# A change to a kernel

A Trainium2 kernel in raw Bass. Each change is traced through the code before it is run; then its result is given, and at the end why.

## The inputs

The reference program's inputs, by name, type and shape:

~~~text
x: float32 [32, 64, 512]
ctx_4096: float32 [32, 64, 512]
L0_xattn_Wq: float32 [64, 64]
L0_xattn_bq: float32 [64]
L0_xattn_Wk: float32 [64, 64]
L0_xattn_bk: float32 [64]
L0_xattn_Wv: float32 [64, 64]
L0_xattn_bv: float32 [64]
L0_xattn_Wo: float32 [64, 64]
L0_xattn_bo: float32 [64]
L0_ffn_w_gate: float32 [1376, 512]
L0_ffn_w_up: float32 [1376, 512]
L0_ffn_w_down: float32 [512, 1376]
L0_ffn_s_gate: float32 [1]
L0_ffn_s_up: float32 [1]
L0_ffn_s_down: float32 [1]
L1_xattn_Wq: float32 [512, 64]
L1_xattn_Wk: float32 [512, 64]
L1_xattn_Wv: float32 [512, 64]
L1_xattn_Wo: float32 [64, 512]
L1_xattn_bo: float32 [64]
L1_xattn_g: float32 [1, 64, 1]
L1_ffn_W: float32 [512, 512]
L1_ffn_b: float32 [512]
L1_ffn_A: float32 [512, 32]
L1_ffn_Bmat: float32 [32, 512]
L1_ffn_LiMEs: float32 [8, 32]
~~~

## The kernel

This version passes the check below. Parts that the changes do not touch are left out, as marked.

~~~python
import math
from contextlib import ExitStack
import concourse.bass as bass
from concourse import mybir
from concourse.alu_op_type import AluOpType as ALU
F32, F16, BF16 = mybir.dt.float32, mybir.dt.float16, mybir.dt.bfloat16
ACT = mybir.ActivationFunctionType
X = mybir.AxisListType.X
P = 128
D = 64
L = 512
HEADS = L // D
NC = L // P
BATCHES = 32
TILES = BATCHES * D // P
HALF = (slice(0, D), slice(D, P))
FF = 1376
# ... lines 18 to 21 left out
ROUND = 12582912.0
SQRT7 = math.sqrt(7.0)
W_SCALE = 64.0
LN_SCALE = 24
KEYS_CTX = 16 * (TILES // 2)
RING = 3
# ... lines 28 to 31 left out
def chunk(ap, c, n=P):
    return ap[:, c * n:(c + 1) * n]
def exists(i, n):
    return not isinstance(i, int) or 0 <= i < n
def wait(eng, sem, value):
    if not isinstance(value, int) or value > 0:
        eng.wait_ge(sem, value)
class Shared:
    pass
class Scope:
    def __init__(self, nc, ctx, tag):
        self.nc, self.ctx, self.tag = nc, ctx, tag
    def sb(self, name, shape, dt=F32):
        return self.ctx.enter_context(self.nc.sbuf_tensor(f"{self.tag}_{name}", shape, dt))
    def ps(self, name, shape, dt=F32):
        return self.ctx.enter_context(self.nc.psum_tensor(f"{self.tag}_{name}", shape, dt))
    def sem(self, name):
        return self.ctx.enter_context(self.nc.semaphore(f"{self.tag}_{name}"))
    def block(self):
        return self.ctx.enter_context(self.nc.Block())
def row_rstd(k, n, start):
    r = k.rs
    def on_vector(dve):
        start(dve)
        dve.tensor_scalar(r.v[:, :], k.mv[:, :, 1], EPS, None, ALU.add).then_inc(r.v_ok, 1)
# ... lines 57 to 61 left out
        dve.tensor_scalar(r.t[:, :], r.t[:, :], -0.5, 1.5, ALU.mult, ALU.add).then_inc(r.t_ok, 1)
        dve.wait_ge(r.t_ok, 3 * n + 3)
        dve.tensor_tensor(k.rstd[:, :], r.y[:, :], r.t[:, :], ALU.mult).then_inc(r.rstd_ok, 1)
        dve.wait_ge(r.rstd_ok, n + 1)
    def on_scalar(act):
        act.wait_ge(r.v_ok, n + 1)
        act.activation(r.ln[:, :], r.v[:, :], ACT.Ln).then_inc(r.ln_ok, 1)
# ... lines 69 to 209 stand in the diff
        rows = min(2 * P, FF - j * P)
        if rows < 2 * P:
            return u // PAIRS, [(j, rows)], src[j * P:FF, :]
        return u // PAIRS, [(j, P), (j + 1, P)], src[j * P:(j + 2) * P, :].rearrange("(c p) d -> p c d", p=P)
    c = u - 2 * PAIRS
    return 2, [(c, P)], a["wd"][c * P:(c + 1) * P, :]
def unit_room(k, u):
    buf = k.ring[:, u % RING, :]
    if u >= 2 * PAIRS:
        return buf
    if u % PAIRS == PAIRS - 1:
        return buf[0:FF - (FFC - 1) * P, 0:L]
    return buf[:, 0:2 * L]
def load_unit(sp, a, k, u):
    n, blocks, src = unit_of(a, u)
    room = unit_room(k, u)
    if len(blocks) == 2:
        room = room.rearrange("p (c d) -> p c d", d=L)
    sp.dma_start(room, src).then_inc(k.unit_in[u % RING], 16)
# ... lines 229 to 249 left out
def later_rows(pool, k, row_ok, n):
    bm, parts = k.late.bm, k.bm_parts
    if n == 0:
        pool.wait_ge(k.b_in, 16 * (2 + k.n_late - k.n_weights))
        pool.tensor_scalar(bm[:, :], bm[:, :], 16.0 / RANK * W_SCALE, None, ALU.mult).then_inc(row_ok, 1)
        pool.wait_ge(row_ok, 1)
        pool.tensor_scalar(k.g8[:, :], k.g8[:, :], math.sqrt(D), None, ALU.mult).then_inc(row_ok, 1)
    elif n == 1:
        pool.wait_ge(row_ok, 2)
        pool.tensor_copy(parts[:, :], bm[:, :]).then_inc(row_ok, 1)
    elif n == 2:
        pool.wait_ge(row_ok, 3)
        for g in (1, 3):
            pool.wait_ge(row_ok, 3 + g // 2)
            r = slice(g * RANK, (g + 1) * RANK)
            pool.tensor_tensor(parts[r, :], bm[r, :], parts[r, :], ALU.subtract).then_inc(row_ok, 1)
def later_weights(pool, k, scaled_ok, whi_ok, wlo_ok, w_in, n):
# ... lines 267 to 271 left out
    if n % 2 == 0:
# ... lines 273 to 278 left out
        pool.tensor_scalar(hi, w, 1.0, 0.0, ALU.mult, ALU.add).then_inc(whi_ok, 1)
    else:
        pool.wait_ge(whi_ok, o + 1)
        pool.tensor_tensor(lo, w, hi, ALU.subtract).then_inc(wlo_ok, 1)
def key_side(nc, a, k):
    with ExitStack() as ctx:
        s = Scope(nc, ctx, "keys")
        cf, c_in = k.cf, k.ctx_in
# ... lines 287 to 293 left out
        eT = [s.sb(f"eT{b}", [P, NC, L]) for b in range(2)]
# ... lines 295 to 299 left out
        psK = [s.ps(f"psK{i}", [P, 2, 512]) for i in range(2)]
        psT = [s.ps(f"psT{b}", [P, 512]) for b in range(2)]
        psG = s.ps("psG", [P, 512])
        psM = s.ps("psM", [P, 512])
        (hi_ok, lo_ok, c_ps, cT_ok, k_ps, mk_ok, ek_ok, t_ps, eT_act, eT_dve, g_ps, gT_ok, m_ps, rl_ok,
         M_ok) = (s.sem(n) for n in (
             "hi_ok lo_ok c_ps cT_ok k_ps mk_ok ek_ok t_ps eT_act eT_dve g_ps gT_ok m_ps rl_ok M_ok").split())
# ... lines 307 to 312 stand in the diff
            return range(3 * t, min(3 * t + 3, UNITS))
        def casts_at(t):
            first = 2 * (t - CAST)
            if t < CAST:
                return range(0)
# ... lines 318 to 324 left out
        def loads_of(u):
            return 16 * (u // RING + 1)
        def recast(v):
            return (UNITS - v % RING + RING - 1) // RING * 16 + 16 * (v // RING + 1)
        nat = a["ctx"].rearrange("(t b) d l -> t (b d) l", b=2)
        @block.sync
        def _(sp):
            xv = a["x"].rearrange("(t b) d l -> (b d) t l", b=2)
            def context(t):
                sp.wait_ge(lo_ok, t - 1)
                sp.wait_ge(c_ps, t - 1)
                sp.dma_start(cf[t % 2][:, :], nat[t]).then_inc(c_in[t % 2], 16)
# ... lines 337 to 341 left out
            def again(v):
                if v < RING:
                    summed(UNITS - RING + (v - UNITS) % RING)
                else:
                    sp.wait_ge(cast_ok, v - RING + 1)
                n, blocks, src = unit_of(a, v)
# ... lines 348 to 350 left out
                sp.dma_start(room, src).then_inc(k.unit_in[v % RING], 16)
            def turn(v):
                n, blocks, src = unit_of(a, v)
                sp.wait_ge(cast_ok, v + 1)
                for m, (j, rows) in enumerate(blocks):
                    if n == 2:
                        sp.dma_start_transpose(k.wdT[:, :, j * P:(j + 1) * P], st[v % 2][:, :]).then_inc(turn_in[v % 2], 16)
                    else:
# ... lines 359 to 368 stand in the diff
                        k.x_in[t - 4], 16)
                for u in sums_at(t + 1):
                    summed(u - RING)
                    load_unit(sp, a, k, u)
                if t == CAST - 1:
                    for v in range(RING):
                        again(v)
                for v in casts_at(t):
# ... lines 377 to 382 stand in the diff
        def _(pool):
            def high(t):
                pool.wait_ge(c_in[t % 2], 16 * (t // 2) + 16)
                wait(pool, k_ps, NC * (t - 1))
                pool.tensor_scalar(cs_hi[t % 2][:, :], cf[t % 2][:, :], 1.0, 0.0, ALU.mult, ALU.add).then_inc(hi_ok, 1)
            def ternary(v):
                n, blocks, src = unit_of(a, v)
                w = FF if n == 2 else L * len(blocks)
                r = k.ring[:, v % RING, 0:w]
                pool.wait_ge(k.unit_in[v % RING], recast(v))
                pool.tensor_scalar(r, r, k.winv[:, n:n + 1], ROUND, ALU.mult, ALU.add).then_inc(round_ok, 1)
                pool.wait_ge(round_ok, v + 1)
                pool.tensor_scalar(r, r, ROUND + 1.0, ROUND - 1.0, ALU.min, ALU.max).then_inc(clip_ok, 1)
# ... lines 396 to 401 stand in the diff
                pool.memset(st[p][:, FF:FFC * P], 0.0).then_inc(pad_ok, 1)
            for t in range(TILES):
                if t + 2 < TILES:
                    high(t + 2)
                for v in casts_at(t):
                    if v == 0:
# ... lines 408 to 411 left out
        def _(dve):
            def low(t):
                dve.wait_ge(hi_ok, t + 1)
                wait(dve, k_ps, NC * (t - 1))
                dve.tensor_tensor(cs_lo[t % 2][:, :], cf[t % 2][:, :], cs_hi[t % 2][:, :], ALU.subtract).then_inc(lo_ok, 1)
            def keys_max(t, c):
                dve.wait_ge(k_ps, NC * t + c + 1)
                wait(dve, ek_ok, 2 * NC * (t - 1) + 2 * c + 2)
                dve.tensor_reduce(mk[:, c, :], psK[c % 2][:, :, :], X, ALU.max, negate=True).then_inc(mk_ok, 1)
            def turned(t, j, b):
                dve.wait_ge(t_ps, 2 * NC * t + 2 * j + b + 1)
                wait(dve, g_ps, NC * (t - 1) + j + 1)
                dve.tensor_copy(eT[b][:, j, :], psT[b][:, :]).then_inc(eT_dve, 1)
# ... lines 425 to 428 left out
            def matrix(t):
                dve.wait_ge(rl_ok, t + 1)
                dve.wait_ge(m_ps, t + 1)
                dve.tensor_tensor(k.M[:, 2 * t:2 * t + 2, :, :], psM[:, :].rearrange("p (c b d) -> p b c d", b=2, d=D),
                                  rl[t % 2][:, :, :].unsqueeze(3).broadcast_to([P, 2, NC, D]), ALU.mult).then_inc(M_ok, 1)
            def magnitudes(u):
                dve.wait_ge(k.unit_in[u % RING], loads_of(u))
                n, blocks, src = unit_of(a, u)
                room = unit_room(k, u)
                dve.tensor_reduce(k.wabs[0:room.shape[0], n, u % PAIRS:u % PAIRS + 1], room, X, ALU.add,
                                  apply_absolute_value=True).then_inc(wa_dve, 1)
            def stats(u):
                if u % 4 == 0:
                    dve.wait_ge(k.x_in[u // 4], 16)
                wait(dve, mv_ok, u)
# ... lines 444 to 449 stand in the diff
                dve.wait_ge(inv_ok, 1)
# ... lines 451 to 460 stand in the diff
                        keys_max(t + 1 + (c + 1) // NC, (c + 1) % NC)
                    if t < TILES:
                        if c == NC - 1:
                            turned(t, c, 0)
# ... lines 465 to 470 stand in the diff
                        matrix(t - 1)
                    if c == 3:
                        for u in sums_at(t):
                            if u % 3 == 2:
                                magnitudes(u)
                    if c == 0 and t == CAST - 1:
                        dve.wait_ge(wa_act, UNITS - UNITS // 3)
                        dve.wait_ge(wa_dve, UNITS // 3)
                        dve.tensor_reduce(asum[:, :], k.wabs[:, :, :], X, ALU.add).then_inc(sum_ok, 1)
# ... lines 480 to 486 left out
        def _(act):
            def transposed(t):
                act.wait_ge(c_ps, t + 1)
                wait(act, g_ps, NC * (t - 1))
                act.activation(cT[t % 2][:, :, :].rearrange("p a b -> p (a b)"), psM[:, :], ACT.Copy).then_inc(cT_ok, 1)
            def exponentials(t, c):
                act.wait_ge(mk_ok, NC * t + c + 1)
                wait(act, t_ps, 2 * NC * (t - 1))
                wait(act, rl_ok, t - 1)
                for b in range(2):
                    act.activation(ek[t % 2][b][:, c, :], psK[c % 2][:, b, :], ACT.Exp, bias=mk[:, c, b:b + 1],
                                   accum_out=le[t % 2][:, b, c:c + 1]).then_inc(ek_ok, 1)
            def magnitudes(u):
                act.wait_ge(k.unit_in[u % RING], loads_of(u))
                n, blocks, src = unit_of(a, u)
                room = unit_room(k, u)
                rows = room.shape[0]
# ... lines 504 to 509 stand in the diff
                    transposed(0)
            for t in range(TILES + 1):
                for c in range(NC):
                    if t < TILES and c < NC - 1:
                        act.wait_ge(t_ps, 2 * NC * t + 2 * c + 1)
                        wait(act, g_ps, NC * (t - 1) + c + 1)
                        act.activation(eT[0][:, c, :], psT[0][:, :], ACT.Copy).then_inc(eT_act, 1)
                    if t + 1 + (c + 1) // NC < TILES:
                        exponentials(t + 1 + (c + 1) // NC, (c + 1) % NC)
                    if c == 0 and t > 0:
                        act.wait_ge(g_ps, NC * t)
                        wait(act, m_ps, t - 1)
                        act.activation(gT[:, :], psG[:, :], ACT.Copy).then_inc(gT_ok, 1)
# ... lines 523 to 529 left out
        def _(pe):
            def context(t):
                pe.wait_ge(lo_ok, t + 1)
                wait(pe, M_ok, t - 2)
                for c in range(NC):
                    mm = pe.transpose(chunk(psM, c), chunk(cf[t % 2], c), k.ident[:, :])
                mm.then_inc(c_ps, 1)
            def keys(t, c):
                pe.wait_ge(lo_ok, t + 1)
                wait(pe, ek_ok, 2 * NC * t + 2 * c - 2)
                products = ((k.wk_hi, cs_hi[t % 2]), (k.wk_hi, cs_lo[t % 2]), (k.wk_lo, cs_hi[t % 2]))
                for n, (w, x) in enumerate(products):
                    for b in range(2):
                        mm = pe.matmul(psK[c % 2][:, b, :], w[HALF[b], c * P:(c + 1) * P], x[HALF[b], :],
                                       start=n == 0, stop=n == 2)
                mm.then_inc(k_ps, 1)
            def turn(t, j, b):
# ... lines 547 to 551 left out
                for c in range(NC):
                    mm = pe.transpose(chunk(psT[b], c), chunk(ek[t % 2][b][:, c, :], j), k.ident[:, :])
                mm.then_inc(t_ps, 1)
            def gather(t, j):
# ... lines 556 to 561 left out
                for b in range(2):
                    mm = pe.matmul(psG[HALF[b], :], cT[t % 2][:, j, b * D:(b + 1) * D], eT[b][:, j, :], start=j == 0,
                                   stop=j == NC - 1)
                mm.then_inc(g_ps, 1)
            def matrix(t):
                pe.wait_ge(gT_ok, t + 1)
                pe.wait_ge(cT_ok, min(t + 3, TILES))
                wait(pe, M_ok, t)
                for n in range(HEADS):
# ... lines 571 to 580 stand in the diff
                        keys(t + 1 + (c + 1) // NC, (c + 1) % NC)
                    if t < TILES:
                        turn(t, c, 0)
                        turn(t, c, 1)
# ... lines 585 to 588 left out
                    if c == 1 and t + 1 < TILES:
                        if t == CAST:
                            pe.wait_ge(inv_ok, 1)
                        context(t + 1)
                    if c == 2 and t > 0:
                        matrix(t - 1)
                    if c == 3 and t == CAST - 1:
                        pe.wait_ge(sum_ok, 1)
                        pe.wait_ge(M_ok, t)
                        pe.matmul(psM[:, 0:3], k.ones32[:, :], asum[:, :], start=True, stop=True).then_inc(sum_ps, 1)
def load_context0(sp, a, k, i):
    nat = a["ctx"].rearrange("(t b) d l -> t (b d) l", b=2)
    sp.dma_start(k.ctx_n[i % 2][:, :], nat[i]).then_inc(k.ctx_in[i % 2], 16)
def attention0(nc, a, k):
    with ExitStack() as ctx:
        s = Scope(nc, ctx, "att0")
# ... lines 605 to 610 left out
        ctx_n, ctx_in = k.ctx_n, k.ctx_in
# ... lines 612 to 626 left out
        psV = s.ps("psV", [P, 2, 512])
        psWO = s.ps("psWO", [P, 2, 512])
        (nmean_ok, xn_ok, qk_ps, qk_ok, v_ps, v_ok, s_ps, mx_ok, sh_ok, ex_ok, sm_ok, rs_ok, pn_ok, w_ps, wp_ok, o_ps, x_ok,
         st_ok, mv_ok, ab_ok, row_ok, scaled_ok, whi_ok, wlo_ok, w_in) = (s.sem(n) for n in (
# ... lines 631 to 633 left out
        block = s.block()
# ... lines 635 to 637 left out
        def _(sp):
            ctx.enter_context(nc.allow_non_contiguous_dma(reason="256 numbers"))
            def turn(o):
                sp.wait_ge(wlo_ok, o + 1)
                sp.dma_start_transpose(k.WT_hi[:, :, o * P:(o + 1) * P], late.w_hi[o % 2][:, :]).then_inc(w_in, 16)
                sp.dma_start_transpose(k.WT_lo[:, :, o * P:(o + 1) * P], late.w_lo[o % 2][:, :]).then_inc(w_in, 16)
            load_context0(sp, a, k, 0)
            load_context0(sp, a, k, 1)
            for i in range(TILES):
                if i >= 2:
                    sp.wait_ge(v_ps, i - 1)
                    load_context0(sp, a, k, i)
                for n in range(i * late_each, min(i * late_each + late_each, len(loads))):
                    dst, src = loads[n]
                    sp.dma_start(dst, src).then_inc(k.late_in if n < k.n_weights else k.b_in, 16)
                if i >= W_STEP + 3 and (i - W_STEP - 3) % 2 == 0 and (i - W_STEP - 3) // 2 < NC:
                    turn((i - W_STEP - 3) // 2)
            sp.wait_ge(w_in, 32 * NC)
            sp.wait_ge(k.b_in, 16 * (2 + k.n_late - k.n_weights))
            sp.wait_ge(k.late_in, 16 * k.n_weights)
        @block.gpsimd
        def _(pool):
# ... lines 660 to 666 left out
            for i in range(TILES):
                if i == ROW_STEP + 3:
                    pool.wait_ge(row_ok, 5)
# ... lines 670 to 672 left out
                wait(pool, w_ps, i)
# ... lines 674 to 681 left out
        def _(dve):
# ... lines 683 to 688 left out
            def shifted(i):
                s4 = psS[:, :, 0:NC * D].rearrange("p r (c e) -> p r c e", e=D)
                dve.wait_ge(s_ps, i + 1)
                dve.tensor_reduce(mx[:, :, :], s4, X, ALU.max).then_inc(mx_ok, 1)
                dve.wait_ge(mx_ok, i + 1)
                wait(dve, ex_ok, i)
                dve.tensor_tensor(sh[:, :, :, :], s4, mx[:, :, :].unsqueeze(3).broadcast_to([P, 2, NC, D]),
                                  ALU.subtract).then_inc(sh_ok, 1)
            def sums(i):
                dve.wait_ge(ex_ok, i + 1)
                dve.tensor_reduce(sm[:, :, :], ex[:, :, :, :], X, ALU.add).then_inc(sm_ok, 1)
# ... lines 700 to 702 left out
            def result(t):
                dve.wait_ge(o_ps, t + 1)
                dve.scalar_tensor_tensor(out=k.x[:, t, :].rearrange("p (r n) -> p r n", r=2),
                                         in0=psWO[:, :, NC * D:2 * NC * D], scalar=k.bo2[:, :],
                                         in1=k.x[:, t, :].rearrange("p (r n) -> p r n", r=2),
                                         op0=ALU.add, op1=ALU.add).then_inc(x_ok, 1)
# ... lines 709 to 720 left out
        def _(act):
            def heads(i):
                act.wait_ge(qk_ps, i + 1)
                wait(act, s_ps, i)
                act.activation(qk[:, :, :, :, :].rearrange("p b m c d -> p (b m c d)"),
                               psQK[:, :, :].rearrange("p b n -> p (b n)"), ACT.Copy).then_inc(qk_ok, 1)
            def values(i):
                act.wait_ge(v_ps, i + 1)
                wait(act, o_ps, i - 2)
                act.activation(v[i % 3][:, :, :, :].rearrange("p b c d -> p b (c d)"), psV[:, :, 0:NC * D], ACT.Identity,
                               bias=k.bv2[:, :]).then_inc(v_ok, 1)
            def projected(t):
                act.wait_ge(w_ps, t + 1)
                wait(act, o_ps, t)
                act.activation(wp[:, :, :, :].rearrange("p b c d -> p b (c d)"), psWO[:, :, 0:NC * D],
                               ACT.Copy).then_inc(wp_ok, 1)
# ... lines 737 to 760 left out
        def _(pe):
            def projections(i):
# ... lines 763 to 766 left out
                pe.wait_ge(ctx_in[i % 2], KEYS_CTX + 16 * (i // 2) + 16)
# ... lines 768 to 824 left out
def feed_forward(nc, a, k):
    with ExitStack() as ctx:
# ... lines 827 to 845 left out
        psG = [s.ps(f"psG{i}", [P, 512]) for i in range(3)]
# ... lines 847 to 856 left out
        block = s.block()
        NB = len(FFB)
        @block.sync
        def _(sp):
            def turn_x(i):
                sp.wait_ge(xq_ok, i + 1)
                wait(sp, u_ps, NB * (i - 1))
                sp.dma_start_transpose(xT[i % 2][:, :, :], xq[i % 2][:, :]).then_inc(xT_in[i % 2], 16)
            def turn_h(i):
                sp.wait_ge(hq_ok, i + 1)
                wait(sp, d_ps, i - 1)
                sp.dma_start_transpose(hT[i % 2][:, :, :], hq[i % 2][:, :]).then_inc(hT_in[i % 2], 16)
            turn_x(0)
            turn_x(1)
            for i in range(TILES):
                if i + 2 < TILES:
                    turn_x(i + 2)
                turn_h(i)
        @block.gpsimd
        def _(pool):
            for i in range(TILES):
                pool.wait_ge(qs_ok, i + 1)
                wait(pool, hq_ok, i - 1)
                pool.tensor_scalar(hr[i % 2], h[i % 2], qs[i % 2][:, :], ROUND, ALU.mult, ALU.add).then_inc(hr_ok, 1)
        @block.vector
        def _(dve):
# ... lines 883 to 959 left out
        def _(act):
            def gate(i, n):
                w = FFB[n][1] - FFB[n][0]
                act.wait_ge(g_ps, NB * i + n + 1)
                act.activation(r1[n][:, 0:w], psG[n][:, 0:w], ACT.Relu, scale=k.sg[:, i:i + 1]).then_inc(r1_ok, 1)
                act.wait_ge(r1_ok, NB * i + n + 1)
                wait(act, h_ok, NB * (i - 1) + n + 1)
                act.activation(r2[n][:, 0:w], r1[n][:, 0:w], ACT.Square).then_inc(r2_ok, 1)
            def rounded(i):
                act.wait_ge(hr_ok, i + 1)
                wait(act, hT_in[i % 2], 16 * (i // 2))
                act.activation(hq[i % 2][:, 0:FF], hr[i % 2], ACT.Identity, bias=k.m_minus[:, :]).then_inc(hq_ok, 1)
            act_x(act)
            act.wait_ge(pad_ok, 2)
            act.wait_ge(sc_ok, 7)
            for i in range(TILES + 1):
                for n in range(NB):
                    if i < TILES:
                        gate(i, n)
                if i > 0:
                    rounded(i - 1)
        @block.tensor
        def _(pe):
# ... lines 983 to 1008 left out
def query_side(nc, a, k):
    with ExitStack() as ctx:
# ... lines 1011 to 1029 left out
        psQ = [s.ps(f"psQ{i}", [P, 2, 512]) for i in range(2)]
# ... lines 1031 to 1038 left out
        block = s.block()
# ... lines 1040 to 1046 left out
        def _(dve):
# ... lines 1048 to 1095 left out
        def _(pool):
# ... lines 1097 to 1126 left out
        def _(act):
# ... lines 1128 to 1174 left out
        def _(pe):
# ... lines 1176 to 1189 left out
            def fold(g):
                pe.wait_ge(mT_ok, g + 1)
                for b in range(2):
                    rows = slice(32 * b, 32 * b + 32)
# ... lines 1194 to 1234 left out
def projection(nc, a, k):
    with ExitStack() as ctx:
# ... lines 1237 to 1246 left out
        block = s.block()
        @block.sync
        def _(sp):
            for i in range(TILES):
                sp.wait_ge(xhi_ok, i + 1)
                sp.wait_ge(xlo_ok, i + 1)
                wait(sp, h_ps, i - 2)
                sp.dma_start_transpose(x_T[i % 3][:, :, :], x_n[i % 3][:, :, :].rearrange("p a b -> p (a b)")).then_inc(
                    xT_in[i % 3], 16)
        @block.gpsimd
        def _(pool):
            for i in range(TILES):
                pool.wait_ge(xs_ok, i + 1)
                pool.tensor_tensor(k.x[:, i, :], k.x[:, i, :], k.b_full[:, :], ALU.add).then_inc(b_ok, 1)
        @block.scalar
        def _(act):
            def high(i):
                act.wait_ge(xs_ok, i + 1)
                wait(act, xT_in[i % 3], 16 * (i // 3))
                act.activation(x_n[i % 3][:, 0, :], x_s[i % 2][:, :], ACT.Copy).then_inc(xhi_ok, 1)
            act_x(act)
            high(0)
            high(1)
            for i in range(TILES):
                if i + 2 < TILES:
                    high(i + 2)
                act.wait_ge(z_ps, i + 1)
                act.activation(k.zT[:, i, :], psZ[i % 2][:, 0:P], ACT.Copy, scale=1.0 / W_SCALE).then_inc(z_ok, 1)
        @block.vector
        def _(dve):
# ... lines 1277 to 1291 left out
            for i in range(TILES):
# ... lines 1293 to 1300 left out
                dve.scalar_tensor_tensor(out=k.x[:, i, :], in0=psH[i % 2][:, :], scalar=1.0 / W_SCALE, in1=k.x[:, i, :],
                                         op0=ALU.mult, op1=ALU.add).then_inc(x_ok, 1)
        @block.tensor
        def _(pe):
            for i in range(TILES):
                p = i % 2
                hi = [x_T[i % 3][:, c, :] for c in range(NC)]
                lo = [x_T[i % 3][:, NC + c, :] for c in range(NC)]
                pe.wait_ge(xT_in[i % 3], 16 * (i // 3) + 16)
                wait(pe, z_ok, i - 1)
                parts = ((k.A_hi, hi), (k.A_lo, hi), (k.A_hi, lo))
                for m, (w, xT) in enumerate(parts):
                    for c in range(NC):
                        mm = pe.matmul(psZ[p][:, 0:P], w[:, c, :], xT[c], start=m == 0 and c == 0,
                                       stop=m == 2 and c == NC - 1)
                mm.then_inc(z_ps, 1)
                wait(pe, x_ok, i - 1)
                wait(pe, hs_ok, i - 1)
                parts = ((hi, k.WT_hi), (hi, k.WT_lo), (lo, k.WT_hi))
                for m, (xT, w) in enumerate(parts):
                    for c in range(NC):
                        mm = pe.matmul(psH[p][:, :], xT[c], w[:, c, :], start=m == 0 and c == 0,
                                       stop=m == 2 and c == NC - 1)
                mm.then_inc(h_ps, 1)
def experts(nc, a, k):
    TE = [P, TILES, EXPERTS]
    with ExitStack() as ctx:
# ... lines 1328 to 1345 left out
        a_ps, lnk, act_ok, p_ps, zp_ok, zs_ok, z_fin, d_ps, o_ok = (
            s.sem(n) for n in "a_ps lnk act_ok p_ps zp_ok zs_ok z_fin d_ps o_ok".split())
        wT_ps, wT_ok, done_v = (s.sem(n) for n in ("wT_ps", "wT_ok", "done_v"))
        store = k.store
        block = s.block()
# ... lines 1351 to 1354 left out
        def _(dve):
# ... lines 1356 to 1404 left out
            for q in range(4):
                dve.tensor_copy(wT[:, q, :].rearrange("p (n two) -> p n two", two=2),
                                w4[:, q].broadcast_to([P, D, 2])).then_inc(wT_ok, 1)
            def tiles(buf, q):
                return buf[:, :].rearrange("p (g q n) -> p q g n", q=4, n=P)[:, q]
            def product(q):
                dve.wait_ge(p_ps, q + 1)
                dve.tensor_tensor(tiles(zp, q), psP[:, q, :].rearrange("p (g n) -> p g n", n=P), k.zT[:, q:TILES:4, :],
                                  ALU.mult).then_inc(zp_ok, 1)
            product(0)
            for q in range(4):
# ... lines 1416 to 1418 left out
                dve.tensor_tensor(tiles(zs, q)[D:P], tiles(zp, q)[D:P], tiles(zs, q)[D:P], ALU.subtract).then_inc(z_fin, 1)
                for n in range(4 * q, 4 * q + 4):
                    dve.wait_ge(d_ps, n + 1)
                    t = order[n]
                    dve.scalar_tensor_tensor(out=k.x[:, t, :], in0=psD[n % 4][:, :], scalar=1.0 / W_SCALE,
                                             in1=k.x[:, t, :], op0=ALU.mult, op1=ALU.add).then_inc(o_ok, 1)
        @block.scalar
        def _(act):
            act.wait_ge(done_v, 3)
            act.activation(e[:, :, :], lg[:, :, :], ACT.Exp).then_inc(act_ok, 1)
            act.wait_ge(done_v, 4)
            act.activation(w[:, :, :], u[:, :, :], ACT.Exp, scale=-2.0).then_inc(act_ok, 1)
            for q in range(4):
                act.wait_ge(zp_ok, q + 1)
                act.activation(zs[:, :].rearrange("p (g q n) -> p q g n", q=4, n=P)[:, q],
                               zp[:, :].rearrange("p (g q n) -> p q g n", q=4, n=P)[:, q], ACT.Copy).then_inc(zs_ok, 1)
        @block.sync
        def _(sp):
            for n, t in enumerate(order):
                sp.wait_ge(o_ok, n + 1)
                sp.dma_start(out[t], k.x[:, t, :]).then_inc(store, 16)
            sp.wait_ge(store, 16 * TILES)
        @block.tensor
        def _(pe):
# ... lines 1443 to 1447 left out
            pe.transpose(psB[0:2, 0:P], mx2[:, :], k.ident[:, :]).then_inc(a_ps, 1)
# ... lines 1449 to 1462 left out
            for n, t in enumerate(order):
# ... lines 1464 to 1466 left out
                pe.matmul(psD[n % 4][:, :], chunk(zs, t), k.bm_parts[:, :], start=True, stop=True).then_inc(d_ps, 1)
def program(nc, a):
    with ExitStack() as ctx:
# ... lines 1470 to 1476 left out
        k.rs.v_ok, k.rs.ln_ok, k.rs.y_ok, k.rs.t_ok, k.rs.rstd_ok = (
            s.sem("rs_" + n) for n in ("v_ok", "ln_ok", "y_ok", "t_ok", "rstd_ok"))
        k.xabs = s.sb("xabs", [P, TILES])
        k.ident = s.sb("ident", [P, P])
        k.ident16 = s.sb("ident16", [P, P], BF16)
        k.ones = s.sb("ones", [P, P], BF16)
        k.ones32 = s.sb("ones32", [P, P])
        k.ind = s.sb("ind", [P, L], BF16)
        k.blk = s.sb("blk", [P, P])
        k.odd = s.sb("odd", [P, 1])
        k.m_minus = s.sb("m_minus", [P, 1])
        k.half_ln = s.sb("half_ln", [P, 1])
        k.bias_rows = s.sb("bias_rows", [P, L], BF16)
        k.b_full = s.sb("b_full", [P, L])
        k.bv2, k.bo2, k.bo1, k.g8 = (s.sb(n, [P, 1]) for n in ("bv2", "bo2", "bo1", "g8"))
        k.wT0 = s.sb("wT0", [P, 4, D])
        k.wq_hi, k.wq_lo, k.wk_hi, k.wk_lo = (s.sb(n, [P, L], F16) for n in ("wq_hi", "wq_lo", "wk_hi", "wk_lo"))
        k.wv_wo = s.sb("wv_wo", [P, HEADS, P])
# ... lines 1495 to 1500 left out
        k.wabs = s.sb("wabs", [P, 3, PAIRS])
        k.wmean, k.winv = (s.sb(n, [P, 3]) for n in ("wmean", "winv"))
        k.ring = s.sb("ring", [P, RING, FF])
# ... lines 1504 to 1507 left out
        k.unit_in = [s.sem(f"unit_in{n}") for n in range(RING)]
        k.x_in = [s.sem(f"x_in{n}") for n in range(4)]
        k.store = s.sem("store")
        k.late_in = s.sem("late_in")
        k.b_in = s.sem("b_in")
        k.ctx_in = [s.sem(f"ctx_in{p}") for p in range(2)]
        with ExitStack() as ctx_m:
            m = Scope(nc, ctx_m, "all")
            k.M = m.sb("M", [P, BATCHES, NC, D])
            with ExitStack() as ctx_w:
                w = Scope(nc, ctx_w, "all")
                k.wgT = w.sb("wgT", [P, NC, FF], BF16)
                k.wuT = w.sb("wuT", [P, NC, FF], BF16)
                k.wdT = w.sb("wdT", [P, FFC, L], BF16)
# ... lines 1522 to 1528 stand in the diff
            query_side(nc, a, k)
        k.zT = s.sb("zT", [P, TILES, P])
        k.Hs = s.sb("Hs", [P, TILES, EXPERTS])
        projection(nc, a, k)
        experts(nc, a, k)
_INS = dict(x="x", ctx_4096="ctx", L0_xattn_Wq="Wq0", L0_xattn_bq="bq0", L0_xattn_Wk="Wk0", L0_xattn_bk="bk0",
            L0_xattn_Wv="Wv0", L0_xattn_bv="bv0", L0_xattn_Wo="Wo0", L0_xattn_bo="bo0", L0_ffn_w_gate="wg",
            L0_ffn_w_up="wu", L0_ffn_w_down="wd", L0_ffn_s_gate="sg", L0_ffn_s_up="su", L0_ffn_s_down="sd",
            L1_xattn_Wq="Wq1", L1_xattn_Wk="Wk1", L1_xattn_Wv="Wv1", L1_xattn_Wo="Wo1", L1_xattn_bo="bo1",
# ... lines 1538 to 1553 left out
~~~

## The check

Each version is built for the chip and then run in the instruction-level simulator with its race detector on. The run must end, and the outputs must be finite and agree with the reference within bounds. A version can fail by a data race, a semaphore race, a deadlock, NaN or inf, wrong values, a read of memory that it has not written, or a refusal by the build. The simulator fills memory that was never written with NaN and refuses most reads of bytes that still belong to an earlier tile.

## Change 1, to the kernel above

~~~diff
--- before.py
+++ after.py
@@ -69,141 +69,6 @@
         act.wait_ge(r.ln_ok, n + 1)
         act.activation(r.y[:, :], r.ln[:, :], ACT.Exp, scale=-0.5).then_inc(r.y_ok, 1)
     return on_vector, on_scalar
-def prepare(nc, a, k):
-    with ExitStack() as ctx:
-        s = Scope(nc, ctx, "prep")
-        wdup = s.sb("wdup", [P, 2, NC, P])
-        wo1 = s.sb("wo1", [D, L])
-        wv1 = s.sb("wv1", [P, NC, D])
-        wo1T = s.sb("wo1T", [P, NC, D])
-        w_two = s.sb("w_two", [P, 4, D])
-        brow = s.sb("brow", [1, 2, D])
-        part = s.sb("part", [1, 2, D], BF16)
-        rest = s.sb("rest", [1, 2, D])
-        psK, psQ, psO, psW = (s.ps("ps" + n, [P, 512]) for n in "KQOW")
-        psV = [s.ps(f"psV{r}", [P, 512]) for r in range(2)]
-        zero_ok, ident_ok, const_ok, k_in, q_in, vo_in, two_in, t_ps, hi_ok, oT_ok, row_ok = (
-            s.sem(n) for n in "zero_ok ident_ok const_ok k_in q_in vo_in two_in t_ps hi_ok oT_ok row_ok".split())
-        K_TURNED, O_TURNED, Q_TURNED, TWO_TURNED, PRODUCT = 1, 2, 3, 4, 5
-        block = s.block()
-        nat = a["ctx"].rearrange("(t b) d l -> t (b d) l", b=2)
-        @block.sync
-        def _(sp):
-            for h in range(2):
-                sp.dma_start(wdup[:, 1, :, h * D:(h + 1) * D], a["Wk1"].rearrange("(c p) d -> p c d", p=P)).then_inc(k_in, 16)
-            sp.dma_start(k.cf[0][:, :], nat[0]).then_inc(k.ctx_in[0], 16)
-            sp.dma_start(wv1[:, :, :], a["Wv1"].rearrange("(c p) d -> p c d", p=P)).then_inc(vo_in, 16)
-            sp.dma_start(wo1[:, :], a["Wo1"]).then_inc(vo_in, 16)
-            for h in range(2):
-                sp.dma_start(wdup[:, 0, :, h * D:(h + 1) * D], a["Wq1"].rearrange("(c p) d -> p c d", p=P)).then_inc(q_in, 16)
-            sp.dma_start(k.cf[1][:, :], nat[1]).then_inc(k.ctx_in[1], 16)
-            for u in range(RING):
-                load_unit(sp, a, k, u)
-        @block.scalar
-        def _(act):
-            act.dma_start(brow[0:1, 0, :], a["bq0"].unsqueeze(0)).then_inc(k.b_in, 16)
-            act.dma_start(brow[0:1, 1, :], a["bk0"].unsqueeze(0)).then_inc(k.b_in, 16)
-            for n, w in enumerate((a["Wq0"], a["Wk0"], a["Wv0"], a["Wo0"])):
-                for h in range(2):
-                    act.dma_start(w_two[HALF[h], n, :], w).then_inc(two_in, 16)
-            for h in range(2):
-                act.dma_start(k.bv2[HALF[h], :], a["bv0"].unsqueeze(1)).then_inc(two_in, 16)
-                act.dma_start(k.bo2[HALF[h], :], a["bo0"].unsqueeze(1)).then_inc(two_in, 16)
-            act.preload_act_table_set("natural_log_exp_and_others")
-            act.wait_ge(t_ps, K_TURNED)
-            act.activation(k.wk_hi[:, :], psK[:, :], ACT.Copy).then_inc(hi_ok, 1)
-            act.wait_ge(t_ps, Q_TURNED)
-            act.activation(k.wq_hi[:, :], psQ[:, :], ACT.Copy).then_inc(hi_ok, 1)
-            act.wait_ge(t_ps, TWO_TURNED)
-            for h in range(2):
-                act.activation(k.wT0[HALF[h], :, :],
-                               psW[0:D, :].rearrange("p (n m) -> p n m", n=4)[:, :, h * D:(h + 1) * D],
-                               ACT.Copy).then_inc(hi_ok, 1)
-            act.wait_ge(two_in, 16 * 12)
-        @block.gpsimd
-        def _(pool):
-            pool.memset(k.ident[:, :], 0.0).then_inc(zero_ok, 1)
-            pool.memset(k.ind[:, :], 0.0).then_inc(zero_ok, 1)
-            pool.wait_ge(zero_ok, 2)
-            pool.affine_select(out=k.ident[:, :], in_=k.ident[:, :], compare_op=ALU.not_equal, fill=1.0, base=0,
-                               pattern=[[-1, P]], channel_multiplier=1).then_inc(ident_ok, 1)
-            iv = k.ind[0:32, :].rearrange("p (h d) -> p h d", h=HEADS)
-            pool.affine_select(out=iv, in_=iv, compare_op=ALU.not_equal, fill=1.0, base=0,
-                               pattern=[[-1, HEADS], [0, D]], channel_multiplier=1).then_inc(ident_ok, 1)
-            pool.memset(k.wv_wo[:, :, :], 0.0).then_inc(zero_ok, 1)
-        @block.vector
-        def _(dve):
-            consts = ((k.ones, 1.0), (k.ones32, 1.0), (k.bias_rows, 0.0), (k.blk, 0.0), (k.m_minus, -ROUND),
-                      (k.half_ln, 0.5 * LN_SCALE * math.log(2.0)))
-            for buf, value in consts:
-                dve.memset(buf[:, :], value).then_inc(const_ok, 1)
-            dve.memset(k.wabs[:, :, :], 0.0).then_inc(const_ok, 1)
-            dve.wait_ge(const_ok, len(consts) + 1)
-            for h in range(2):
-                dve.memset(k.blk[HALF[h], h * D:(h + 1) * D], 1.0).then_inc(const_ok, 1)
-            def biases():
-                dve.wait_ge(k.b_in, 16 * 2)
-                dve.tensor_copy(part[:, :, :], brow[:, :, :]).then_inc(row_ok, 1)
-                dve.wait_ge(row_ok, 1)
-                dve.tensor_tensor(rest[:, :, :], brow[:, :, :], part[:, :, :], ALU.subtract).then_inc(row_ok, 1)
-                def spread(partition, src):
-                    for n in range(2):
-                        dve.tensor_copy(k.bias_rows[partition:partition + 1, n * NC * D:(n + 1) * NC * D].rearrange(
-                                            "p (c d) -> p c d", d=D),
-                                        src[0:1, n, :].unsqueeze(1).broadcast_to([1, NC, D])).then_inc(row_ok, 1)
-                spread(0, part)
-                dve.wait_ge(row_ok, 4)
-                dve.tensor_copy(part[:, :, :], rest[:, :, :]).then_inc(row_ok, 1)
-                dve.wait_ge(row_ok, 5)
-                dve.tensor_tensor(rest[:, :, :], rest[:, :, :], part[:, :, :], ALU.subtract).then_inc(row_ok, 1)
-                spread(32, part)
-                dve.wait_ge(row_ok, 6)
-                spread(64, rest)
-            dve.wait_ge(ident_ok, 2)
-            dve.tensor_copy(k.ident16[:, :], k.ident[:, :]).then_inc(const_ok, 1)
-            for g in (1, 2):
-                dve.tensor_copy(k.ind[32 * g:32 * g + 32, :], k.ind[0:32, :]).then_inc(const_ok, 1)
-            dve.tensor_reduce(k.odd[:, :], k.ident[:, :].rearrange("p (n two) -> p two n", two=2)[:, 1, :], X,
-                              ALU.add).then_inc(const_ok, 1)
-            dve.wait_ge(hi_ok, 1)
-            dve.tensor_tensor(k.wk_lo[:, :], psK[:, :], k.wk_hi[:, :], ALU.subtract).then_inc(const_ok, 1)
-            dve.wait_ge(t_ps, O_TURNED)
-            dve.tensor_copy(wo1T[:, :, :], psO[:, 0:NC * D].rearrange("p (n m) -> p n m", n=NC)).then_inc(oT_ok, 1)
-            dve.wait_ge(hi_ok, 2)
-            dve.tensor_tensor(k.wq_lo[:, :], psQ[:, :], k.wq_hi[:, :], ALU.subtract).then_inc(const_ok, 1)
-            biases()
-            dve.wait_ge(t_ps, PRODUCT)
-            dve.wait_ge(zero_ok, 3)
-            for r in range(2):
-                for b, rows in enumerate(HALF):
-                    dve.tensor_scalar(k.wv_wo[rows, r:HEADS:2, b * D:(b + 1) * D],
-                                      psV[r][0:D, :].rearrange("p (h m) -> p h m", h=HEADS)[:, r:HEADS:2, :],
-                                      D ** -0.5, None, ALU.mult).then_inc(const_ok, 1)
-        @block.tensor
-        def _(pe):
-            pe.wait_ge(ident_ok, 1)
-            pe.wait_ge(k_in, 16 * 2)
-            for c in range(NC):
-                mm = pe.transpose(chunk(psK, c), wdup[:, 1, c, :], k.ident[:, :])
-            mm.then_inc(t_ps, 1)
-            pe.wait_ge(vo_in, 16 * 2)
-            for c in range(NC):
-                mm = pe.transpose(psO[:, c * D:(c + 1) * D], chunk(wo1, c), k.ident[0:D, 0:D])
-            mm.then_inc(t_ps, 1)
-            pe.wait_ge(q_in, 16 * 2)
-            for c in range(NC):
-                mm = pe.transpose(chunk(psQ, c), wdup[:, 0, c, :], k.ident[:, :])
-            mm.then_inc(t_ps, 1)
-            pe.wait_ge(two_in, 16 * 12)
-            for n in range(4):
-                mm = pe.transpose(chunk(psW, n)[0:D, :], w_two[:, n, :], k.ident[:, :])
-            mm.then_inc(t_ps, 1)
-            pe.wait_ge(oT_ok, 1)
-            for h in range(HEADS):
-                r = HALF[h % 2]
-                mm = pe.matmul(psV[h % 2][0:D, h * D:(h + 1) * D], wv1[r, h // 2, :], wo1T[r, h // 2, :],
-                               start=True, stop=True)
-            mm.then_inc(t_ps, 1)
 def unit_of(a, u):
     if u < 2 * PAIRS:
         src, j = a["wg" if u < PAIRS else "wu"], u % PAIRS * 2
@@ -307,6 +172,19 @@
         wa_act, wa_dve, sum_ok, sum_ps, inv_ok, pad_ok, round_ok, clip_ok, cast_ok, st_ok, mv_ok = (s.sem(n) for n in (
             "wa_act wa_dve sum_ok sum_ps inv_ok pad_ok round_ok clip_ok cast_ok st_ok mv_ok").split())
         turn_in = [s.sem(f"turn_in{p}") for p in range(2)]
+        zero_ok, ident_ok, const_ok, wk_in, wq_in, vo_in, two_in, w_ps, wkhi_ok, w_ok, row_ok = (s.sem(n) for n in (
+            "zero_ok ident_ok const_ok wk_in wq_in vo_in two_in w_ps wkhi_ok w_ok row_ok").split())
+        wdup = eT[1][:, 0:2, :].rearrange("p m (c d) -> p m c d", c=NC)
+        wo1 = s.sb("wo1", [D, L])
+        wv1 = s.sb("wv1", [P, NC, D])
+        wo1T = s.sb("wo1T", [P, NC, D])
+        w_two = s.sb("w_two", [D, 4, D])
+        brow = s.sb("brow", [1, 2, D])
+        part = s.sb("part", [1, 2, D], BF16)
+        rest = s.sb("rest", [1, 2, D])
+        CONSTS = 9
+        K_TURNED, O_TURNED, TWO_TURNED, Q_TURNED, PRODUCT = 1, 2, 3, 4, 5
+        WK_OK, O_OK, WQ_OK, TWO_OK, VO_OK = 1, 2, 3, 5, 9
         vec_x, act_x = row_rstd(k, 0, lambda e: e.wait_ge(mv_ok, TILES))
         block = s.block()
         def sums_at(t):
@@ -359,10 +237,25 @@
                         wT = k.wuT if n else k.wgT
                         sp.dma_start_transpose(wT[:, :, j * P:j * P + rows],
                                                st[v % 2][0:rows, m * L:(m + 1) * L]).then_inc(turn_in[v % 2], 16)
+            for h in range(2):
+                sp.dma_start(wdup[:, 1, :, h * D:(h + 1) * D], a["Wk1"].rearrange("(c p) d -> p c d", p=P)).then_inc(wk_in, 16)
+            sp.dma_start(cf[1][:, :], nat[1]).then_inc(c_in[1], 16)
+            for n, w in enumerate((a["Wq0"], a["Wk0"], a["Wv0"], a["Wo0"])):
+                sp.dma_start(w_two[:, n, :], w).then_inc(two_in, 16)
+            for h in range(2):
+                sp.dma_start(wdup[:, 0, :, h * D:(h + 1) * D], a["Wq1"].rearrange("(c p) d -> p c d", p=P)).then_inc(wq_in, 16)
+            for n, w in enumerate((a["bq0"], a["bk0"])):
+                sp.dma_start(brow[0:1, n, :], w.unsqueeze(0)).then_inc(k.b_in, 16)
+            for u in range(RING):
+                load_unit(sp, a, k, u)
             context(2)
             for t in range(TILES):
                 if t + 3 < TILES:
                     context(t + 3)
+                if t == 2:
+                    for h in range(2):
+                        sp.dma_start(k.bv2[HALF[h], :], a["bv0"].unsqueeze(1)).then_inc(two_in, 16)
+                        sp.dma_start(k.bo2[HALF[h], :], a["bo0"].unsqueeze(1)).then_inc(two_in, 16)
                 if 4 <= t < 8:
                     g = TILES // 4
                     sp.dma_start(k.x[:, g * (t - 4):g * (t - 3), :], xv[:, g * (t - 4):g * (t - 3), :]).then_inc(
@@ -377,6 +270,7 @@
                     turn(v)
                     if v + RING < UNITS:
                         again(v + RING)
+            sp.wait_ge(two_in, 16 * 8)
             sp.wait_ge(turn_in[0], turned_by(UNITS - 2))
             sp.wait_ge(turn_in[1], turned_by(UNITS - 1))
         @block.gpsimd
@@ -396,6 +290,15 @@
                 pool.wait_ge(clip_ok, v + 1)
                 wait(pool, turn_in[v % 2], turned_by(v - 2))
                 pool.tensor_scalar(st[v % 2][:, 0:w], r, -ROUND, 0.0, ALU.add, ALU.add).then_inc(cast_ok, 1)
+            pool.memset(k.ident[:, :], 0.0).then_inc(zero_ok, 1)
+            pool.memset(k.ind[:, :], 0.0).then_inc(zero_ok, 1)
+            pool.wait_ge(zero_ok, 2)
+            pool.affine_select(out=k.ident[:, :], in_=k.ident[:, :], compare_op=ALU.not_equal, fill=1.0, base=0,
+                               pattern=[[-1, P]], channel_multiplier=1).then_inc(ident_ok, 1)
+            iv = k.ind[0:32, :].rearrange("p (h d) -> p h d", h=HEADS)
+            pool.affine_select(out=iv, in_=iv, compare_op=ALU.not_equal, fill=1.0, base=0,
+                               pattern=[[-1, HEADS], [0, D]], channel_multiplier=1).then_inc(ident_ok, 1)
+            pool.memset(k.wv_wo[:, :, :], 0.0).then_inc(zero_ok, 1)
             high(0)
             high(1)
             for p in range(2):
@@ -444,6 +347,27 @@
                 dve.bn_stats(six[:, :], k.x[:, u, :]).then_inc(st_ok, 1)
                 dve.wait_ge(st_ok, u + 1)
                 dve.bn_aggr(k.mv[:, u, :], six[:, :]).then_inc(mv_ok, 1)
+            def spread(partition, src):
+                for n in range(2):
+                    dve.tensor_copy(k.bias_rows[partition:partition + 1, n * NC * D:(n + 1) * NC * D].rearrange(
+                                        "p (c d) -> p c d", d=D),
+                                    src[0:1, n, :].unsqueeze(1).broadcast_to([1, NC, D])).then_inc(row_ok, 1)
+            def biases(n):
+                if n == 0:
+                    dve.wait_ge(k.b_in, 16 * 2)
+                    dve.tensor_copy(part[:, :, :], brow[:, :, :]).then_inc(row_ok, 1)
+                    dve.wait_ge(row_ok, 1)
+                    dve.tensor_tensor(rest[:, :, :], brow[:, :, :], part[:, :, :], ALU.subtract).then_inc(row_ok, 1)
+                    spread(0, part)
+                elif n == 1:
+                    dve.wait_ge(row_ok, 4)
+                    dve.tensor_copy(part[:, :, :], rest[:, :, :]).then_inc(row_ok, 1)
+                    dve.wait_ge(row_ok, 5)
+                    dve.tensor_tensor(rest[:, :, :], rest[:, :, :], part[:, :, :], ALU.subtract).then_inc(row_ok, 1)
+                    spread(32, part)
+                else:
+                    dve.wait_ge(row_ok, 6)
+                    spread(64, rest)
             def scales():
                 dve.wait_ge(sum_ps, 1)
                 dve.tensor_scalar(k.wmean[:, :], psM[:, 0:3], 1.0 / (FF * L), None, ALU.mult).then_inc(inv_ok, 1)
@@ -451,10 +375,44 @@
                 dve.tensor_scalar(den[:, :], k.wmean[:, :], EPS, None, ALU.add).then_inc(inv_ok, 1)
                 dve.wait_ge(inv_ok, 2)
                 dve.reciprocal(k.winv[:, :], den[:, :]).then_inc(inv_ok, 1)
+            consts = ((k.bias_rows, 0.0), (k.ones, 1.0), (k.ones32, 1.0), (k.blk, 0.0), (k.m_minus, -ROUND),
+                      (k.half_ln, 0.5 * LN_SCALE * math.log(2.0)))
+            for buf, value in consts:
+                dve.memset(buf[:, :], value).then_inc(const_ok, 1)
+            dve.memset(k.wabs[:, :, :], 0.0).then_inc(const_ok, 1)
+            dve.wait_ge(const_ok, len(consts) + 1)
+            for h in range(2):
+                dve.memset(k.blk[HALF[h], h * D:(h + 1) * D], 1.0).then_inc(const_ok, 1)
+            dve.wait_ge(ident_ok, 2)
+            dve.tensor_copy(k.ident16[:, :], k.ident[:, :]).then_inc(const_ok, 1)
+            for g in (1, 2):
+                dve.tensor_copy(k.ind[32 * g:32 * g + 32, :], k.ind[0:32, :]).then_inc(const_ok, 1)
+            dve.tensor_reduce(k.odd[:, :], k.ident[:, :].rearrange("p (n two) -> p two n", two=2)[:, 1, :], X,
+                              ALU.add).then_inc(const_ok, 1)
+            dve.wait_ge(wkhi_ok, 1)
+            dve.tensor_tensor(k.wk_lo[:, :], psT[0][:, :], k.wk_hi[:, :], ALU.subtract).then_inc(w_ok, 1)
             low(0)
+            dve.wait_ge(w_ps, O_TURNED)
+            dve.tensor_copy(wo1T[:, :, :], psG[:, 0:NC * D].rearrange("p (n m) -> p n m", n=NC)).then_inc(w_ok, 1)
             low(1)
-            for c in range(NC + 1):
-                keys_max(c // NC, c % NC)
+            keys_max(0, 0)
+            keys_max(0, 1)
+            dve.wait_ge(w_ps, Q_TURNED)
+            dve.tensor_copy(k.wq_hi[:, :], psT[1][:, :]).then_inc(wkhi_ok, 1)
+            dve.wait_ge(wkhi_ok, 2)
+            dve.tensor_tensor(k.wq_lo[:, :], psT[1][:, :], k.wq_hi[:, :], ALU.subtract).then_inc(w_ok, 1)
+            keys_max(0, 2)
+            for h in range(2):
+                dve.tensor_copy(k.wT0[HALF[h], :, :], psT[0][0:D, 0:4 * D].rearrange("p (n m) -> p n m", n=4)).then_inc(w_ok, 1)
+            keys_max(0, 3)
+            dve.wait_ge(w_ps, PRODUCT)
+            dve.wait_ge(zero_ok, 3)
+            for r, bank in enumerate((psG, psT[1])):
+                for b, rows in enumerate(HALF):
+                    dve.tensor_scalar(k.wv_wo[rows, r:HEADS:2, b * D:(b + 1) * D],
+                                      bank[0:D, :].rearrange("p (h m) -> p h m", h=HEADS)[:, r:HEADS:2, :],
+                                      D ** -0.5, None, ALU.mult).then_inc(w_ok, 1)
+            keys_max(1, 0)
             for t in range(TILES + 1):
                 for c in range(NC):
                     if t + 1 + (c + 1) // NC < TILES:
@@ -465,6 +423,8 @@
                         turned(t, c, 1)
                     if c == 0 and t < TILES:
                         sums(t)
+                    if c == 0 and 1 <= t < 4:
+                        biases(t - 1)
                     if c == 1 and t + 2 < TILES:
                         low(t + 2)
                     if c == 2 and t > 0:
@@ -504,6 +464,13 @@
                 wait(act, wa_act, u // 3 * 2 + u % 3)
                 act.activation(st[0][0:rows, 0:room.shape[1]], room, ACT.Abs,
                                accum_out=k.wabs[0:rows, n, u % PAIRS:u % PAIRS + 1]).then_inc(wa_act, 1)
+            act.dma_start(cf[0][:, :], nat[0]).then_inc(c_in[0], 16)
+            act.dma_start(wv1[:, :, :], a["Wv1"].rearrange("(c p) d -> p c d", p=P)).then_inc(vo_in, 16)
+            act.dma_start(wo1[:, :], a["Wo1"]).then_inc(vo_in, 16)
+            act.preload_act_table_set("natural_log_exp_and_others")
+            act.wait_ge(w_ps, K_TURNED)
+            act.activation(k.wk_hi[:, :], psT[0][:, :], ACT.Copy).then_inc(wkhi_ok, 1)
+            act.wait_ge(const_ok, CONSTS)
             for c in range(NC + 1):
                 exponentials(c // NC, c % NC)
                 if c == 2:
@@ -571,10 +538,48 @@
                     mm = pe.matmul(chunk(psM, n // 2)[HALF[n % 2], :], gT[:, n * D:(n + 1) * D], k.wv_wo[:, n, :],
                                    start=True, stop=True)
                 mm.then_inc(m_ps, 1)
-            for c in range(NC + 1):
-                keys(c // NC, c % NC)
-                if c == 0:
-                    context(0)
+            def turned_keys():
+                pe.wait_ge(ident_ok, 1)
+                pe.wait_ge(wk_in, 16 * 2)
+                for c in range(NC):
+                    mm = pe.transpose(chunk(psT[0], c), wdup[:, 1, c, :], k.ident[:, :])
+                mm.then_inc(w_ps, 1)
+            def turned_output():
+                pe.wait_ge(vo_in, 16 * 2)
+                for c in range(NC):
+                    mm = pe.transpose(psG[:, c * D:(c + 1) * D], chunk(wo1, c), k.ident[0:D, 0:D])
+                mm.then_inc(w_ps, 1)
+            def turned_two():
+                pe.wait_ge(two_in, 16 * 4)
+                for n in range(4):
+                    mm = pe.transpose(psT[0][0:D, n * D:(n + 1) * D], w_two[:, n, :], k.ident[0:D, 0:D])
+                mm.then_inc(w_ps, 1)
+            def turned_queries():
+                pe.wait_ge(wq_in, 16 * 2)
+                for c in range(NC):
+                    mm = pe.transpose(chunk(psT[1], c), wdup[:, 0, c, :], k.ident[:, :])
+                mm.then_inc(w_ps, 1)
+            def product():
+                pe.wait_ge(w_ok, WQ_OK)
+                for h in range(HEADS):
+                    r = HALF[h % 2]
+                    mm = pe.matmul((psG, psT[1])[h % 2][0:D, h * D:(h + 1) * D], wv1[r, h // 2, :], wo1T[r, h // 2, :],
+                                   start=True, stop=True)
+                mm.then_inc(w_ps, 1)
+            turned_keys()
+            turned_output()
+            pe.wait_ge(w_ok, WK_OK)
+            keys(0, 0)
+            keys(0, 1)
+            context(0)
+            turned_two()
+            turned_queries()
+            keys(0, 2)
+            product()
+            keys(0, 3)
+            pe.wait_ge(const_ok, CONSTS)
+            keys(1, 0)
+            pe.wait_ge(w_ok, VO_OK)
             for t in range(TILES + 1):
                 for c in range(NC):
                     if t + 1 + (c + 1) // NC < TILES:
@@ -1522,7 +1527,6 @@
                 with ExitStack() as ctx_c:
                     c = Scope(nc, ctx_c, "all")
                     k.cf = [c.sb(f"cf{p}", [P, L]) for p in range(2)]
-                    prepare(nc, a, k)
                     key_side(nc, a, k)
                 attention0(nc, a, k)
                 feed_forward(nc, a, k)
~~~

### Trace

**1. The hunks, in order.**
- `prepare` goes, with its SBUF, its six PSUM banks and eleven semaphores.
- `key_side` gains eleven semaphores, seven small buffers, `wdup` as a view of `eT[1][:, 0:2, :]`, and the constants `CONSTS`, `K_TURNED`..`PRODUCT`, `WK_OK`..`VO_OK`.
- sync: loads of `wdup`, `cf[1]`, `w_two`, `brow` and the ring; at t == 2 loads of `bv2`/`bo2`; a final `two_in` wait.
- gpsimd: `ident`, `ind` and `wv_wo` set up before `high(0)`.
- vector: constants, weight splits, `wT0` and `wv_wo`, interleaved with `low` and `keys_max`; `biases` in three parts at t = 1, 2, 3.
- scalar: loads of `cf[0]`, `wv1`, `wo1`; `wk_hi`.
- tensor: weight transposes and products in `psT`, `psG`, interleaved with `keys`.
- `program`: the `prepare` call goes.

**2. Space and shapes.** PSUM in `key_side`: `psK` takes 2 x 2 banks, `psT` 2, `psG` 1, `psM` 1, so 8, with no new bank. SBUF growth per partition is 2048 + 1024 + 1024 + 1024 + 512 + 256 + 512 = 6400 bytes. The full total needs omitted allocations and cannot be formed; this stays a residual risk. `wdup` is [128, 2, 4, 128] from 2 x 512 fp32, and `wdup[:, 1, c, :]` is [128, 128], as the transpose needs.

**3. Counts.** `const_ok`: six constants, `wabs`, two `blk` halves make 9 = `CONSTS`. `w_ok`: `wk_lo` 1, `wo1T` 2, `wq_lo` 3, `wT0` 4 and 5, `wv_wo` 6 to 9. `w_ps` follows the tensor order: keys 1, output 2, two 3, queries 4, product 5. All match the constants.

**4. Does `wdup` collide with `eT[1]`?** The DMAs write it first; PE waits `wk_in` 32 and `wq_in` 32. The first other writer is `turned(0, 0, 1)`, behind `dve.wait_ge(t_ps, 2)`. That increment comes from `turn(0, 0, 1)`, later on PE than `turned_queries`, and matmuls complete in program order. Vector also waited `w_ps` 4. ACT writes only `eT[0]`.

**5. `psT[0]`.** `turned_keys` fills it and `w_ps` becomes 1. ACT reads it into `wk_hi`; vector reads it after `wkhi_ok` 1 and posts `w_ok` 1. PE passes `pe.wait_ge(w_ok, WK_OK)` before `keys(0, 0)`, so `turned_two` cannot overtake either reader. Vector copies `wT0` after `w_ps` 4, which is beyond `TWO_TURNED` = 3. The next PE write is `turn(0, 0, 0)`, after `w_ok` 9.

**6. `psT[1]` and `psG`.** `turned_queries` fills `psT[1]`; vector reads it twice, ending in `w_ok` 3. `turned_output` fills `psG`; vector reads it for `w_ok` 2. `product` waits 3, covering both. Its outputs are read after `w_ps` 5, and loop writes to these banks follow `pe.wait_ge(w_ok, VO_OK)`. Could two row tiles meet in one bank, which the Trainium skill's PSUM page says errors? Even h uses rows 0:64 with `psG`, odd h rows 64:128 with `psT[1]`. They are split.

**7. Can the prologue deadlock?** PE needs `ident_ok`, `wk_in`, `vo_in`, none of which waits on PE. Then `w_ok` 1 needs vector constants, `ident_ok` 2 and ACT's `wkhi_ok` 1, which needs only `w_ps` 1. `keys(0, 0)` and `keys(0, 1)` need `lo_ok` 1: `cf[0]`, `high(0)`, `low(0)`. Vector's `O_TURNED` wait is met already; `low(1)` needs `cf[1]`, issued without a wait. `keys_max(0, 0)` and (0, 1) need `k_ps` 1, 2. PE runs `context(0)`, `turned_two`, `turned_queries`. `keys(0, 2)` needs `ek_ok` 2, from ACT after `const_ok` 9 and `mk_ok` 1. `product` needs `w_ok` 3, which needs `w_ps` 4, already sent. `keys(0, 3)` needs `ek_ok` 4, from `mk_ok` 2. Vector then takes `k_ps` 3, `k_ps` 4 and `w_ps` 5. `keys(1, 0)` needs `ek_ok` 6, from `mk_ok` 3. Its `k_ps` 5 lets `keys_max(1, 0)` go, and `w_ok` 9 was sent before that. No cycle appears.

**8. `wkhi_ok` has two incrementing engines.** Could the wait for 1 be met by vector's own increment? Vector posts the second only after passing `wait_ge(wkhi_ok, 1)`, so ACT's is always first, and the wait for 2 needs both.

**9. `two_in`.** PE waits for 64 = four `w_two` loads. Could the later four loads fill it early? SP issues them at t == 2, after `context(3)` at t = 0 waited `c_ps` 2. That comes from PE's `context(1)`, behind `turned_two`. SP's end wait of 128 covers all eight. Likewise ACT's increment of `c_in[0]` precedes SP's: `context(2)` waits `lo_ok` 1, reached only through `c_in[0]` = 16. Each parity still receives eight increments by the end, as `KEYS_CTX` requires.

**10. `biases` in parts.** At t = 1: `part` 1, `rest` 2, `spread(0)` 3 and 4. At t = 2 the wait for 4 covers `part`'s readers and the written `rest`; then 5, a wait, 6, and `spread(32)` 7 and 8. At t = 3 the wait for 6 covers `rest`. `bias_rows` was zeroed ahead of the wait for 7 on `const_ok`. `brow` adds 32 to `k.b_in`, keeping the `2 +` in `attention0`'s waits true.

**11. Constants and `wv_wo`.** `ident` reaches PE by `ident_ok`. `wabs` is zeroed before ACT's `magnitudes` by `const_ok` 9; `ones32` likewise for PE. Pool's zeroing of `wv_wo` precedes vector's writes by `zero_ok` 3, and `matrix` runs after `w_ok` 9. `ident16`, `ind` and `odd` show no reader in the printed parts of this block.

**12. Legality and values.** `wk_lo` and `wq_lo` each take one PSUM input and one SBUF input, within the Vector engine's one-PSUM-tensor rule. `w_two` is no longer doubled: `turned_two` makes [64, 64] pieces and both halves of `wT0` copy them, the same values as before. `wq_hi` moves to vector with the same fp16 destination. Gpsimd touches no PSUM. SP's DMA transposes remain the only transposing stream; ACT's added DMAs are plain.

**13. Old prologue duties.** The removed loops ran `keys` and `keys_max` five times with `context(0)` between. The new lines cover (0, 0) to (0, 3) and (1, 0) once on each engine. ACT's own loop of five is unchanged, and `transposed(0)` at c = 2 needs `c_ps` 1, which PE posts before `keys(0, 2)`. `context(2)` overwrites `cf[0]` after `lo_ok` 1 and `c_ps` 1, so after all three readers.

**14. Weighing.** No printed line leaves an access unordered or a count wrong. The riskiest new access is the borrowed `psT`/`psG` banks together with the `wdup` alias; `pe.wait_ge(w_ok, VO_OK)` closes the banks, and the `t_ps` wait closes the alias. What remains is the SBUF total, which the omitted lines hide. The forecast is a pass.

Verdict before the run: it passes the check (chance of passing: 86 in 100).

### Result

The version passed the check. It also gave the right result on a Trainium2 chip.

## Why change 1 passed

A near version failed with a data race:

~~~text
RaceCondition: Serialization hazard (Pool instruction with Q7 core 0 writing SBUF partitions 32-47 then Pool instruction with Q7 core 2 writing SBUF partitions 32-47): the earlier instruction is Pool instruction #20 and engine Pool is only synchronized with Pool instructions through #18 when the current instruction issues; two Q7 cores both reading, or both writing, the same 16 SBUF partitions at the same time can corrupt data and hang the Pool engine (seen on trn2 hardware). Make the Pool engine wait for the earlier instruction's completion before it issues the current one.
Earlier instruction:
[cut]
~~~

From that version to this one:

~~~diff
--- before.py
+++ after.py
@@ -291,23 +291,4 @@
                 wait(pool, turn_in[v % 2], turned_by(v - 2))
                 pool.tensor_scalar(st[v % 2][:, 0:w], r, -ROUND, 0.0, ALU.add, ALU.add).then_inc(cast_ok, 1)
-            def biases():
-                pool.wait_ge(k.b_in, 16 * 2)
-                pool.wait_ge(const_ok, CONSTS)
-                pool.tensor_copy(part[:, :, :], brow[:, :, :]).then_inc(row_ok, 1)
-                pool.wait_ge(row_ok, 1)
-                pool.tensor_tensor(rest[:, :, :], brow[:, :, :], part[:, :, :], ALU.subtract).then_inc(row_ok, 1)
-                def spread(partition, src):
-                    for n in range(2):
-                        pool.tensor_copy(k.bias_rows[partition:partition + 1, n * NC * D:(n + 1) * NC * D].rearrange(
-                                             "p (c d) -> p c d", d=D),
-                                         src[0:1, n, :].unsqueeze(1).broadcast_to([1, NC, D])).then_inc(row_ok, 1)
-                spread(0, part)
-                pool.wait_ge(row_ok, 4)
-                pool.tensor_copy(part[:, :, :], rest[:, :, :]).then_inc(row_ok, 1)
-                pool.wait_ge(row_ok, 5)
-                pool.tensor_tensor(rest[:, :, :], rest[:, :, :], part[:, :, :], ALU.subtract).then_inc(row_ok, 1)
-                spread(32, part)
-                pool.wait_ge(row_ok, 6)
-                spread(64, rest)
             pool.memset(k.ident[:, :], 0.0).then_inc(zero_ok, 1)
             pool.memset(k.ind[:, :], 0.0).then_inc(zero_ok, 1)
@@ -321,5 +302,4 @@
             high(0)
             high(1)
-            biases()
             for p in range(2):
                 pool.memset(st[p][:, FF:FFC * P], 0.0).then_inc(pad_ok, 1)
@@ -368,4 +348,25 @@
                 dve.wait_ge(st_ok, u + 1)
                 dve.bn_aggr(k.mv[:, u, :], six[:, :]).then_inc(mv_ok, 1)
+            def spread(partition, src):
+                for n in range(2):
+                    dve.tensor_copy(k.bias_rows[partition:partition + 1, n * NC * D:(n + 1) * NC * D].rearrange(
+                                        "p (c d) -> p c d", d=D),
+                                    src[0:1, n, :].unsqueeze(1).broadcast_to([1, NC, D])).then_inc(row_ok, 1)
+            def biases(n):
+                if n == 0:
+                    dve.wait_ge(k.b_in, 16 * 2)
+                    dve.tensor_copy(part[:, :, :], brow[:, :, :]).then_inc(row_ok, 1)
+                    dve.wait_ge(row_ok, 1)
+                    dve.tensor_tensor(rest[:, :, :], brow[:, :, :], part[:, :, :], ALU.subtract).then_inc(row_ok, 1)
+                    spread(0, part)
+                elif n == 1:
+                    dve.wait_ge(row_ok, 4)
+                    dve.tensor_copy(part[:, :, :], rest[:, :, :]).then_inc(row_ok, 1)
+                    dve.wait_ge(row_ok, 5)
+                    dve.tensor_tensor(rest[:, :, :], rest[:, :, :], part[:, :, :], ALU.subtract).then_inc(row_ok, 1)
+                    spread(32, part)
+                else:
+                    dve.wait_ge(row_ok, 6)
+                    spread(64, rest)
             def scales():
                 dve.wait_ge(sum_ps, 1)
@@ -423,4 +424,6 @@
                     if c == 0 and t < TILES:
                         sums(t)
+                    if c == 0 and 1 <= t < 4:
+                        biases(t - 1)
                     if c == 1 and t + 2 < TILES:
                         low(t + 2)
~~~

The passing version could most easily have broken in how the `bias_rows` work shares an engine with other instructions.

In the near version `biases()` ran on Pool, between `high(1)` and the `st` padding. There `spread(32, part)` writes an operand that starts at partition 32, so Q7 core 0 writes partitions 32-47. In this block only that call fits the first half of the message. The second instruction is likely `pool.memset(st[p][:, FF:FFC * P], 0.0)`. It starts at partition 0, so core 2 takes 32-47. The message is cut before it prints either instruction, but its numbers fit: synchronized through #18 is the subtraction that `row_ok` 6 counts, and #20 is the second `spread(32, part)` copy.

No Pool wait between them covers the `spread(32, part)` copies: `pool.wait_ge(row_ok, 6)` stands before `spread(64, rest)` and counts only to the subtraction. The rule comes from the message: two Q7 cores must not both write, or both read, the same 16 partitions without a completion wait.

The passing version issues these copies as `dve.tensor_copy`, called by `biases(t - 1)`. Vector has no Q7 split. The printed Pool operands in this block (`ident`, `ind`, `iv`, `wv_wo`, `cf`, `cs_hi`, `ring`, `winv`, `st`) start at partition 0, so each 16-partition group keeps one core. The data chain is kept by the waits for `row_ok` 1, 4, 5 and 6.

The trace in hindsight. The forecast was right. Steps 3 to 10 carried it. Steps 10 and 11 order the `bias_rows` and Pool work by data, but no step asks which Q7 core serves which partitions, the near version's fault.

Step 7, "Vector's `O_TURNED` wait is met already", holds in its argument because PE issues `turned_output()` before `keys(0, 0)` and needs only `vo_in` for it. The step leaves that reason out: `wkhi_ok` 1 alone guarantees only `w_ps` 1, while `O_TURNED` is 2.

Step 11, "`ident16`, `ind` and `odd` show no reader": vector itself reads `k.ind[0:32, :]`, after `ident_ok` 2.

Step 2's SBUF total rested on left-out lines; the pass settles that it fits.

To carry over. When small single-partition writes move between engines, check on Pool the start partition of each operand against its neighbours: where both cover the same 16 partitions and both are read or both written, a different start puts another Q7 core on them, and a wait on the earlier instruction's completion or an explicit drain is then needed even where the buffers differ.
